# A change to a kernel

A Trainium2 kernel in raw Bass. Each change is traced through the code before it is run; then its result is given, and at the end why.

## The inputs

From the reference program:

~~~python
kernel_name = 'mk_vit_tower_d4_tok_img512_r4_fbfe20'
~~~

The reference program's inputs, by name, type and shape:

~~~text
x: float32 [64, 3, 96, 96]
L0_tok_w: float32 [128, 768]
L0_tok_b: float32 [128]
L0_attn_w_qkv: float32 [384, 128]
L0_attn_w_proj: float32 [128, 128]
L0_attn_b_proj: float32 [128]
L0_attn_ln_gamma: float32 [128]
L0_attn_ln_beta: float32 [128]
L0_ffn_rw: float32 [7, 128]
L0_ffn_rb: float32 [7]
L0_ffn_w1: float32 [8, 128, 512]
L0_ffn_b1: float32 [8, 512]
L0_ffn_w2: float32 [8, 512, 128]
L0_ffn_b2: float32 [8, 128]
L1_attn_W_in: float32 [128, 772]
L1_attn_conv_w: float32 [512, 4]
L1_attn_conv_b: float32 [512]
L1_attn_dt_bias: float32 [4]
L1_attn_A_log: float32 [4]
L1_attn_D_skip: float32 [4]
L1_attn_gnorm_w: float32 [256]
L1_attn_W_out: float32 [256, 128]
L1_attn_n1_g: float32 [128]
L1_attn_n1_b: float32 [128]
L1_attn_ffn_w1: float32 [128, 512]
L1_attn_ffn_b1: float32 [512]
L1_attn_ffn_w2: float32 [512, 128]
L1_attn_ffn_b2: float32 [128]
L1_attn_n3_g: float32 [128]
L1_attn_n3_b: float32 [128]
L1_ffn_Wr: float32 [128, 8]
L1_ffn_br: float32 [8]
L1_ffn_W1: float32 [8, 128, 512]
L1_ffn_b1: float32 [8, 512]
L1_ffn_W2: float32 [8, 512, 128]
L1_ffn_b2: float32 [8, 128]
L2_attn_WQ: float32 [8, 128, 64]
L2_attn_WV: float32 [8, 128, 64]
L2_attn_WU: float32 [512, 128]
L2_ffn_Wg: float32 [128, 8]
L2_ffn_W1: float32 [8, 128, 256]
L2_ffn_b1: float32 [8, 256]
L2_ffn_W2: float32 [8, 256, 128]
L2_ffn_b2: float32 [8, 128]
L3_attn_wq: float32 [8, 64, 16]
L3_attn_wk: float32 [8, 64, 16]
L3_attn_wv: float32 [8, 64, 16]
L3_attn_wo: float32 [128, 512]
L3_attn_gamma: float32 [128]
L3_attn_beta: float32 [128]
L3_ffn_r_w1: float32 [128, 32]
L3_ffn_r_b1: float32 [32]
L3_ffn_r_w2: float32 [32, 3]
L3_ffn_r_b2: float32 [3]
L3_ffn_wq0: float32 [128, 128]
L3_ffn_wk0: float32 [128, 128]
L3_ffn_wv0: float32 [128, 128]
L3_ffn_wo0: float32 [128, 128]
L3_ffn_wq1: float32 [128, 128]
L3_ffn_wk1: float32 [128, 64]
L3_ffn_wv1: float32 [128, 64]
L3_ffn_wo1: float32 [128, 128]
L3_ffn_wq2: float32 [128, 128]
L3_ffn_wk2: float32 [128, 16]
L3_ffn_wv2: float32 [128, 16]
L3_ffn_wo2: float32 [128, 128]
~~~

## The kernel

This version passes the check below. Parts that the changes do not touch are left out, as marked.

~~~python
from contextlib import ExitStack, contextmanager
import numpy as np
import concourse.bass as bass
from concourse import mybir
F32 = mybir.dt.float32
BF16 = mybir.dt.bfloat16
ALU = mybir.AluOpType
ACT = mybir.ActivationFunctionType
AX = mybir.AxisListType.X
BATCH = 64
S = 36
D = 128
# ... lines 13 to 15 left out
P = TB * S
G = -(-BATCH // TB)
NH = 8
HD = 16
SLOT = 32
# ... lines 21 to 25 left out
    first = (depth + 2) // 2 * 2
# ... lines 27 to 33 left out
def live(t, k):
    return not isinstance(t, int) or 0 <= t - k < G
def at_least(eng, sem, value):
    if not isinstance(value, int) or value > 0:
        eng.wait_ge(sem, value)
class Shared:
    pass
class Weights:
    def __init__(self, wv, scale, wqk=None, wo=None, own=None, factors=None):
        self.wqk, self.wv, self.wo, self.scale, self.own, self.factors = wqk, wv, wo, scale, own, factors
# ... lines 44 to 48 left out
        def sem(name):
            made.append(ctx.enter_context(nc.semaphore(f"{prefix}_{name}")))
            return made[-1]
# ... lines 52 to 57 left out
def patch_phase(nc, m, io):
    with ExitStack() as ctx:
        sem = ctx.enter_context(semaphores(nc, "tok"))
        loaded = [sem(f"loaded{c}") for c in range(len(CHUNKS))]
        w_loaded = sem("w_loaded")
        proj_psum = sem("proj_psum")
        biased = sem("biased")
        turned = sem("turned")
        h_ready = sem("h_ready")
        pats = ctx.enter_context(nc.sbuf_tensor("pats", [128, KC, G * P], F32))
        tokw = ctx.enter_context(nc.sbuf_tensor("tokw", [128, KC * D], F32))
        bload = ctx.enter_context(nc.sbuf_tensor("bload", list(io["bconst"].shape), F32))
        hT = ctx.enter_context(nc.sbuf_tensor("tok_hT", [128, 2, QUAD * P], F32))
        block = ctx.enter_context(nc.Block())
        @block.sync
        def _(sp):
            sp.dma_start(m.const[:, :], io["const"]).then_inc(w_loaded, 16)
            sp.dma_start(tokw[:, :], io["tokw"]).then_inc(w_loaded, 16)
            for n, (c, k) in enumerate(CHUNKS):
                sp.dma_start(pats[:, :, c * P:(c + k) * P], io["patches"][:, :, c * P:(c + k) * P]).then_inc(loaded[n], 16)
        @block.tensor
        def _(pe):
            pe.wait_ge(w_loaded, 80)
            def project(n):
                c, k = CHUNKS[n]
                pe.wait_ge(loaded[n], 16)
                at_least(pe, biased, n - 1)
                for kc in range(KC):
                    mm = pe.matmul(m.bank[n % 2][:, 0:k * P], tokw[:, kc * D:(kc + 1) * D],
                                   pats[:, kc, c * P:(c + k) * P], start=(kc == 0), stop=(kc == KC - 1))
                mm.then_inc(proj_psum, 1)
            def turn(n):
                c, k = CHUNKS[n]
                pe.wait_ge(biased, n + 1)
                at_least(pe, h_ready, n - 1)
                for g in range(k):
                    mm = pe.transpose(m.bank[2 + n % 2][0:P, g * D:(g + 1) * D],
                                      hT[:, n % 2, g * P:(g + 1) * P], m.ident[:, :])
                mm.then_inc(turned, 1)
            project(0)
            for n in range(1, len(CHUNKS)):
                project(n)
                turn(n - 1)
            turn(len(CHUNKS) - 1)
        @block.scalar
        def _(act):
            act.dma_start(m.cols[:, :], io["cols"]).then_inc(w_loaded, 16)
            act.dma_start(m.rows[:, :], io["rows"]).then_inc(w_loaded, 16)
            act.dma_start(bload[:, :], io["bconst"]).then_inc(w_loaded, 16)
            act.wait_ge(w_loaded, 80)
            act.activation(m.bconst[:, :], bload[:, :], ACT.Copy)
            for n, (c, k) in enumerate(CHUNKS):
                act.wait_ge(proj_psum, n + 1)
                at_least(act, turned, n - 1)
                act.activation(hT[:, n % 2, 0:k * P], m.bank[n % 2][:, 0:k * P], ACT.Identity,
                               bias=m.col("tok_b")).then_inc(biased, 1)
        @block.vector
        def _(dve):
            for n, (c, k) in enumerate(CHUNKS):
                dve.wait_ge(turned, n + 1)
                dve.tensor_copy(m.H[:, c * D:(c + k) * D], m.bank[2 + n % 2][0:P, 0:k * D]).then_inc(h_ready, 1)
            dve.wait_ge(h_ready, len(CHUNKS))
def attention_phase(nc, m, name, w, hd=HD, nx=1, ending="add", masks=False):
    row = SLOT if hd == HD else hd
    heads_tile = 128 // row
    tiles = NH // heads_tile
    rounds = 2 * tiles // 4
    head_at = [n % tiles * heads_tile + n // tiles for n in range(NH)]
    post_norm = ending == "post_norm"
    depth = 7 if post_norm else 6
    with ExitStack() as ctx:
        sem = ctx.enter_context(semaphores(nc, name))
        sb = lambda s, shape, dt=F32: ctx.enter_context(nc.sbuf_tensor(f"{name}_{s}", shape, dt))
        w_loaded = sem("w_loaded")
        stat_chain = sem("stat_chain")
        var_eps = sem("var_eps")
        rstd_ready = sem("rstd_ready")
        xbase = sem("xbase")
        xn_ready = sem("xn_ready")
        xt_psum = sem("xt_psum")
        xt_ready = sem("xt_ready")
        qk_psum = sem("qk_psum")
        qk_ready = sem("qk_ready")
        v_psum = sem("v_psum")
# ... lines 142 to 157 stand in the diff
        wo = sb("wo", [128, tiles, nx * D])
        bn6 = sb("bn6", [P, 2, 6])
        mv = sb("mv", [P, 2, 2])
        ve = sb("ve", [P, 2, 1])
        rstd = sb("rstd", [P, 2, 1])
        xn = sb("xn", [P, 2, nx, D])
# ... lines 164 to 174 stand in the diff
            f_wk, f_wq, f_same = f_in[:, 0:128], f_in[:, 128:384], f_in[:, 384:640]
            f_wv = lambda c, tile: f_in[:, 640 + c * 256 + tile * 128:640 + c * 256 + (tile + 1) * 128]
            f_wo = lambda c: f_in[:, 1664 + c * 128:1664 + (c + 1) * 128]
            fold_psum = sem("fold_psum")
            folded = sem("folded")
        if masks:
            xb = sb("xb", [P, D])
        if post_norm:
            xres_ready = sem("xres_ready")
            post_stats = sem("post_stats")
            post_eps = sem("post_eps")
            post_rstd = sem("post_rstd")
            post_normed = sem("post_normed")
            post_scaled = sem("post_scaled")
            h_done = sem("h_done")
            yt = sb("yt", [P, 2, D])
            bnb = sb("bnb", [P, 2, 6])
            mvb = sb("mvb", [P, 2, 2])
            veb = sb("veb", [P, 2, 1])
            rstdb = sb("rstdb", [P, 2, 1])
        xbank, obank, ptbank, sbank = m.bank[0], m.bank[2], m.bank[3], m.quad_bank
        qkbank = [m.bank[1], m.quad_bank[:, 2, :]][0:rounds]
        o_at = obank[:, 0:tiles * P]
        z_at = obank[:, tiles * P:2 * tiles * P] if 2 * tiles * P <= 512 else m.quad_bank[:, 3, 0:tiles * P]
        scores = sbank[0:P, 0:heads_tile, 0:tiles * P].rearrange("p b (s j) -> p b s j", s=tiles)
        block = ctx.enter_context(nc.Block())
        @block.sync
        def _(sp):
            if not w.fold:
                sp.dma_start(wqk[:, :, :], w.wqk).then_inc(w_loaded, 16)
                sp.dma_start(wo[:, :, :], w.wo).then_inc(w_loaded, 16)
            else:
                sp.dma_start(wqk[:, 0, 0:256], w.own).then_inc(w_loaded, 16)
                sp.dma_start(f_in[:, :], w.factors).then_inc(w_loaded, 16)
            sp.dma_start(wv[:, :, :], w.wv).then_inc(w_loaded, 16)
        @block.gpsimd
        def _(pool):
            def step(t, par):
                q = 1 - par
                if live(t, 0):
                    g = t
                    pool.wait_ge(stat_chain, g * 2 + 2)
                    at_least(pool, rstd_ready, g)
                    pool.tensor_tensor(ve[:, par, :], mv[:, par, 1:2], m.eps[0:P, :], ALU.add).then_inc(var_eps, 1)
                    pool.wait_ge(var_eps, g + 1)
                    at_least(pool, xn_ready, (g - 1) * nx)
                    pool.tensor_tensor(rstd[:, par, :], ve[:, par, :], m.mhalf[0:P, :], ALU.pow).then_inc(rstd_ready, 1)
                if post_norm and live(t, 1):
                    g = t - 1
                    pool.wait_ge(xn_ready, g + 1)
                    pool.tensor_tensor(m.XN[:, bass.ts(g, D)], xn[:, q, 0, :], m.row("a0_b_proj"), ALU.add).then_inc(xres_ready, 1)
                if post_norm and live(t, 6):
                    g = t - 6
                    pool.wait_ge(post_normed, g + 1)
                    pool.tensor_tensor(yt[:, par, :], yt[:, par, :], m.row("a0_gamma"), ALU.mult).then_inc(post_scaled, 1)
                    pool.wait_ge(post_scaled, g * 2 + 1)
                    pool.tensor_tensor(yt[:, par, :], yt[:, par, :], m.row("a0_beta"), ALU.add).then_inc(post_scaled, 1)
                    pool.wait_ge(post_scaled, g * 2 + 2)
                    h = m.H[:, bass.ts(g, D)]
                    pool.tensor_tensor(h, h, yt[:, par, :], ALU.add).then_inc(h_done, 1)
                if post_norm and live(t, 5):
                    g = t - 5
                    pool.wait_ge(post_stats, g * 2 + 2)
                    pool.tensor_tensor(veb[:, q, :], mvb[:, q, 1:2], m.eps[0:P, :], ALU.add).then_inc(post_eps, 1)
                    pool.wait_ge(post_eps, g + 1)
                    pool.tensor_tensor(rstdb[:, q, :], veb[:, q, :], m.mhalf[0:P, :], ALU.pow).then_inc(post_rstd, 1)
            steps(pool, step, depth)
        @block.tensor
        def _(pe):
            pe.wait_ge(w_loaded, 48)
            if w.fold:
                pe.matmul(m.bank[0][:, 0:256], f_wk, f_wq, start=True, stop=True).then_inc(fold_psum, 1)
                for tile in range(tiles):
                    for c in range(4):
                        mm = pe.matmul(m.bank[1][:, tile * 128:(tile + 1) * 128], f_wv(c, tile), f_wo(c), start=(c == 0), stop=(c == 3))
                mm.then_inc(fold_psum, 1)
                pe.wait_ge(folded, 2)
            pe.wait_ge(pads_set, 1)
            def probabilities(g, q, half):
                pe.wait_ge(exps, g * 2 + (half + 1))
                at_least(pe, pt_ready, g * 2 + half)
                for n in range(4 * half, 4 * half + 4):
                    mm = pe.transpose(ptbank[0:P, n % 4 * P:(n % 4 + 1) * P], E[:, q, n, :], m.ident[0:P, 0:P])
                mm.then_inc(pt_psum, 1)
            def queries_keys(g, par, r):
                at_least(pe, qk_ready, g * rounds + (r - (rounds - 1)))
                for n in range(4):
                    for x in range(nx):
                        c = (4 * r + n) * 128
                        mm = pe.matmul(qkbank[r][:, n * P:(n + 1) * P], wqk[:, x, c:c + 128],
                                       xT[:, par, x, :], start=(x == 0), stop=(x == nx - 1))
                mm.then_inc(qk_psum, 1)
            def step(t, par):
                q = 1 - par
# ... lines 269 to 275 stand in the diff
                    for tile in range(tiles):
                        for b in range(heads_tile):
                            mm = pe.matmul(sbank[0:P, b, tile * P:(tile + 1) * P], qk[row * b:row * b + hd, q, tile, :],
                                           qk[row * b:row * b + hd, q, tiles + tile, :], start=False, stop=(tile == tiles - 1),
                                           skip_group_check=True)
                    mm.then_inc(s_psum, 1)
                if live(t, 4):
                    probabilities(t - 4, par, 0)
                if live(t, 2):
                    g = t - 2
                    pe.wait_ge(xn_ready, g * nx + nx)
                    at_least(pe, v_ready, g - 1)
                    for x in range(nx):
                        mm = pe.transpose(xbank[:, x * P:(x + 1) * P], xn[:, par, x, :], m.ident[0:P, 0:P])
                    mm.then_inc(xt_psum, 1)
                if live(t, 5):
                    g = t - 5
                    pe.wait_ge(o_done, g + 1)
                    if live(t, 2):
                        pe.wait_ge(xt_ready, g + 4)
                    elif live(t, 4):
                        pe.wait_ge(v_ready, g + 2)
                    for tile in range(tiles):
                        o = oT[:, tile * P:(tile + 1) * P]
                        if ending == "channels":
                            mm = pe.matmul(xbank[:, 0:P], wo[:, tile, :], o, start=(tile == 0), stop=(tile == tiles - 1))
                        else:
                            mm = pe.matmul(xbank[0:P, 0:nx * D], o, wo[:, tile, :], start=(tile == 0), stop=(tile == tiles - 1))
                    mm.then_inc(y_psum, 1)
                if live(t, 4):
                    probabilities(t - 4, par, 1)
                if live(t, 2):
                    pe.wait_ge(xt_ready, t - 2 + 1)
                    queries_keys(t - 2, par, 0)
                if live(t, 3):
                    g = t - 3
                    if live(t, 5):
                        pe.wait_ge(y_done, g - 1)
                    elif live(t, 2):
                        pe.wait_ge(xt_ready, g + 2)
                    for x in range(nx):
                        mm = pe.matmul(xbank[0:P, 0:NH * hd], xT[:, q, x, :], wv[:, x, :], start=(x == 0), stop=(x == nx - 1))
                    mm.then_inc(v_psum, 1)
                if live(t, 2) and rounds == 2:
                    queries_keys(t - 2, par, 1)
                if live(t, 4):
                    g = t - 4
                    pe.wait_ge(pt_ready, g * 2 + 2)
# ... lines 324 to 335 stand in the diff
        def _(act):
            act.wait_ge(pads_set, 1)
            def turned(g, par, half):
                act.wait_ge(pt_psum, g * 2 + half + 1)
                at_least(act, o_psum, g - 1)
# ... lines 341 to 349 stand in the diff
                act.activation(qk[:, par, 4 * r:4 * r + 4, :].rearrange("p n j -> p (n j)"), qkbank[r][:, 0:4 * P],
                               ACT.Copy).then_inc(qk_ready, 1)
            def step(t, par):
                q = 1 - par
                if live(t, 4):
                    turned(t - 4, par, 0)
                if live(t, 2):
                    g = t - 2
                    act.wait_ge(xt_psum, g + 1)
                    at_least(act, v_psum, g - 1)
                    act.activation(xT[:, par, :, :].rearrange("p x j -> p (x j)"), xbank[:, 0:nx * P], ACT.Copy).then_inc(xt_ready, 1)
                if live(t, 3):
                    exponentials(t - 3, q, 0)
                if live(t, 4):
                    turned(t - 4, par, 1)
                if live(t, 3):
                    exponentials(t - 3, q, 1)
                if live(t, 2):
                    queries_keys(t - 2, par, 0)
                if live(t, 3):
                    g = t - 3
                    act.wait_ge(v_psum, g + 1)
                    at_least(act, o_psum, g - 1)
                    act.activation(v[:, q, :, 0:hd], xbank[0:P, 0:NH * hd].rearrange("p (n c) -> p n c", n=NH),
                                   ACT.Copy).then_inc(v_ready, 1)
                if live(t, 2) and rounds == 2:
                    queries_keys(t - 2, par, 1)
            steps(act, step, depth)
        @block.vector
        def _(dve):
            if w.fold:
                dve.wait_ge(fold_psum, 1)
                dve.wait_ge(w_loaded, 48)
                dve.tensor_tensor(wqk[:, 0, 256:512], m.bank[0][:, 0:256], f_same, ALU.mult).then_inc(folded, 1)
                dve.wait_ge(fold_psum, 2)
# ... lines 385 to 407 stand in the diff
                    h = m.H[:, bass.ts(g, D)]
                    if masks:
                        for x in range(nx):
                            if x:
                                dve.wait_ge(y_sum, g * (nx - 1) + x)
                            dve.scalar_tensor_tensor(out=h, in0=xbank[0:P, x * D:(x + 1) * D], scalar=m.MSK[:, bass.ds(g * nx + x, 1)],
                                                     in1=h, op0=ALU.mult, op1=ALU.add).then_inc(y_sum if x < nx - 1 else y_done, 1)
                    elif ending == "add":
                        dve.tensor_tensor(h, h, xbank[0:P, 0:D], ALU.add).then_inc(y_done, 1)
                    elif ending == "channels":
                        dve.tensor_copy(m.YT[:, bass.ts(g, P)], xbank[:, 0:P]).then_inc(y_done, 1)
                    else:
                        dve.wait_ge(xres_ready, g + 1)
                        at_least(dve, h_done, g - 1)
                        dve.tensor_tensor(yt[:, q, :], m.XN[:, bass.ts(g, D)], xbank[0:P, 0:D], ALU.add).then_inc(y_done, 1)
                if live(t, 1):
                    g = t - 1
                    dve.wait_ge(rstd_ready, g + 1)
                    at_least(dve, xt_psum, g - 1)
                    if post_norm:
                        at_least(dve, xres_ready, g - 1)
                    x0 = xb[:, :] if masks else xn[:, q, 0, :]
                    if masks:
                        at_least(dve, xn_ready, g * nx)
                    dve.tensor_scalar(x0, m.H[:, bass.ts(g, D)], mv[:, q, 0:1], rstd[:, q, :],
                                      ALU.subtract, ALU.mult).then_inc(xbase if masks else xn_ready, 1)
                    if masks:
                        dve.wait_ge(xbase, g + 1)
                        for x in range(nx):
                            dve.tensor_scalar(xn[:, q, x, :], xb[:, :], m.MSK[:, bass.ds(g * nx + x, 1)], None,
                                              ALU.mult).then_inc(xn_ready, 1)
                if post_norm and live(t, 6):
                    g = t - 6
                    dve.wait_ge(post_rstd, g + 1)
                    dve.tensor_scalar(yt[:, par, :], yt[:, par, :], mvb[:, par, 0:1], rstdb[:, par, :],
                                      ALU.subtract, ALU.mult).then_inc(post_normed, 1)
                if live(t, 0):
                    g = t
                    at_least(dve, var_eps, g - 1)
                    at_least(dve, xn_ready, (g - 1) * nx)
                    dve.bn_stats(bn6[:, par, :], m.H[:, bass.ts(g, D)]).then_inc(stat_chain, 1)
                    dve.drain()
                    dve.bn_aggr(mv[:, par, :], bn6[:, par, :]).then_inc(stat_chain, 1)
                if post_norm and live(t, 5):
                    g = t - 5
                    dve.wait_ge(y_done, g + 1)
# ... lines 454 to 467 stand in the diff
    with ExitStack() as ctx:
        sem = ctx.enter_context(semaphores(nc, name))
        sb = lambda s, shape, dt=F32: ctx.enter_context(nc.sbuf_tensor(f"{name}_{s}", shape, dt))
        w_loaded = sem("w_loaded")
        stat_chain = sem("stat_chain")
        var_eps = sem("var_eps")
        rstd_ready = sem("rstd_ready")
        xn_ready = sem("xn_ready")
        xt_psum = sem("xt_psum")
        xt_ready = sem("xt_ready")
        kept = sem("kept")
        lg_psum = sem("lg_psum")
        lg_ready = sem("lg_ready")
        mean_ready = sem("mean_ready")
        bn6 = sb("bn6", [P, 2, 6])
        mv = sb("mv", [P, 2, 2])
        ve = sb("ve", [P, 2, 1])
        rstd = sb("rstd", [P, 2, 1])
        xn = sb("xn", [P, 2, D])
        xT = sb("xT", [128, 2, P])
        wr = sb("wr", [128, width]) if router is not None else None
        keeps = 2 if keep else 1
        block = ctx.enter_context(nc.Block())
        @block.sync
        def _(sp):
            if router is not None:
                sp.dma_start(wr[:, :], router).then_inc(w_loaded, 16)
        @block.gpsimd
        def _(pool):
            def step(t, par):
                q = 1 - par
                if live(t, 0):
                    g = t
                    pool.wait_ge(stat_chain, g * 2 + 2)
                    at_least(pool, rstd_ready, g)
                    pool.tensor_tensor(ve[:, par, :], mv[:, par, 1:2], m.eps[0:P, :], ALU.add).then_inc(var_eps, 1)
                    pool.wait_ge(var_eps, g + 1)
                    at_least(pool, xn_ready, g - 1)
                    pool.tensor_tensor(rstd[:, par, :], ve[:, par, :], m.mhalf[0:P, :], ALU.pow).then_inc(rstd_ready, 1)
                if live(t, 2):
                    g = t - 2
                    pool.wait_ge(xt_ready, g + 1)
                    pool.tensor_copy(m.XT[:, bass.ts(g, P)], xT[:, par, :]).then_inc(kept, 1)
                    if keep:
                        pool.tensor_copy(m.XN[:, bass.ts(g, D)], xn[:, par, :]).then_inc(kept, 1)
            steps(pool, step, 3)
        @block.tensor
        def _(pe):
            if router is not None:
                pe.wait_ge(w_loaded, 16)
            def step(t, par):
                q = 1 - par
                if live(t, 1):
                    g = t - 1
                    pe.wait_ge(xn_ready, g + 1)
                    at_least(pe, xt_ready, g - 1)
                    pe.transpose(m.bank[q][:, 0:P], xn[:, q, :], m.ident[0:P, 0:P]).then_inc(xt_psum, 1)
                if router is not None and live(t, 2):
                    g = t - 2
                    pe.wait_ge(xt_ready, g + 1)
                    at_least(pe, lg_ready, g - 1)
                    pe.matmul(m.bank[2 + par][0:P, 0:width], xT[:, par, :], wr[:, :], start=True, stop=True).then_inc(lg_psum, 1)
            steps(pe, step, 3)
        @block.scalar
        def _(act):
            def step(t, par):
                q = 1 - par
                if live(t, 1):
                    g = t - 1
                    act.wait_ge(xt_psum, g + 1)
                    at_least(act, kept, (g - 1) * keeps)
                    if router is not None:
                        at_least(act, lg_psum, g - 1)
                    if means:
                        at_least(act, mean_ready, g - 1)
                    act.activation(xT[:, q, :], m.bank[q][:, 0:P], ACT.Copy).then_inc(xt_ready, 1)
            steps(act, step, 3)
        @block.vector
        def _(dve):
            def step(t, par):
# ... lines 548 to 555 left out
                if live(t, 1):
# ... lines 557 to 561 left out
                    dve.tensor_scalar(xn[:, q, :], m.H[:, bass.ts(g, D)], mv[:, q, 0:1], rstd[:, q, :],
                                      ALU.subtract, ALU.mult).then_inc(xn_ready, 1)
                if live(t, 2):
                    g = t - 2
                    if router is not None:
                        dve.wait_ge(lg_psum, g + 1)
                        dve.tensor_tensor(m.LG[:, bass.ts(g, width)], m.bank[2 + par][0:P, 0:width], bias, ALU.add).then_inc(lg_ready, 1)
                    if means:
                        dve.wait_ge(xt_ready, g + 1)
                        dve.tensor_reduce(m.MEANS[:, bass.ds(g * TB, TB)], xT[:, par, :].rearrange("p (b s) -> p b s", s=S),
                                          AX, ALU.add).then_inc(mean_ready, 1)
# ... lines 573 to 582 left out
        sem = ctx.enter_context(semaphores(nc, name))
# ... lines 584 to 604 left out
def first_best(dve, m, then, dst, src, tmp, top, shape):
    w = shape[-1]
    then(dve.tensor_reduce(top, src, AX, ALU.max))
    then(dve.tensor_tensor(tmp, src, top.unsqueeze(2).broadcast_to(shape), ALU.is_ge))
    then(dve.tensor_tensor(tmp, tmp, m.rank[0:shape[0], 0:w].unsqueeze(1).broadcast_to(shape), ALU.mult))
    then(dve.tensor_reduce(top, tmp, AX, ALU.max))
    then(dve.tensor_tensor(dst, tmp, top.unsqueeze(2).broadcast_to(shape), ALU.is_equal))
def best_gates(nc, m, name, best):
    with ExitStack() as ctx:
        sb = lambda s, shape: ctx.enter_context(nc.sbuf_tensor(f"{name}_{s}", shape, F32))
        sem = ctx.enter_context(semaphores(nc, name))
        own = sem("chain")
        exped = sem("exped")
        shifted = sem("shifted")
        top, tot = sb("top", [P, G]), sb("tot", [P, G])
        pr, one, two, tmp = (sb(s, [P, G, 8]) for s in ("pr", "one", "two", "tmp"))
# ... lines 621 to 624 left out
        wide = lambda x: x[:, :].unsqueeze(2).broadcast_to(shape)
        @block.scalar
        def _(act):
            act.wait_ge(shifted, 1)
            act.activation(pr[:, :, :].rearrange("p g e -> p (g e)"), pr[:, :, :].rearrange("p g e -> p (g e)"), ACT.Exp).then_inc(exped, 1)
        @block.vector
        def _(dve):
            then = chained(dve, own)
            then(dve.tensor_reduce(top[:, :], lg, AX, ALU.max))
            dve.tensor_tensor(pr[:, :, :], lg, wide(top), ALU.subtract).then_inc(shifted, 1)
            dve.wait_ge(exped, 1)
            then(dve.tensor_reduce(tot[:, :], pr[:, :, :], AX, ALU.add))
            then(dve.reciprocal(tot[:, :], tot[:, :]))
            then(dve.tensor_tensor(pr[:, :, :], pr[:, :, :], wide(tot), ALU.mult))
            first_best(dve, m, then, one[:, :, :], pr[:, :, :], tmp[:, :, :], top[:, :], shape)
            if best == 1:
                then(dve.tensor_tensor(pr[:, :, :], pr[:, :, :], one[:, :, :], ALU.mult))
                then(dve.tensor_reduce(top[:, :], pr[:, :, :], AX, ALU.max))
                then(dve.reciprocal(tot[:, :], top[:, :]))
                then(dve.tensor_tensor(top[:, :], top[:, :], tot[:, :], ALU.mult))
                then(dve.tensor_tensor(gate, one[:, :, :], wide(top), ALU.mult))
            else:
                then(dve.scalar_tensor_tensor(out=two[:, :, :], in0=one[:, :, :], scalar=-2.0, in1=pr[:, :, :], op0=ALU.mult, op1=ALU.add))
                first_best(dve, m, then, two[:, :, :], two[:, :, :], tmp[:, :, :], top[:, :], shape)
                then(dve.tensor_tensor(one[:, :, :], one[:, :, :], two[:, :, :], ALU.add))
                then(dve.tensor_tensor(gate, pr[:, :, :], one[:, :, :], ALU.mult))
def experts_phase(nc, m, name, w1, w2, b1, func, experts, chunks, b2=None, dst=None):
    nb = len(CHUNKS)
    before = 0 if b2 is None else G
    with ExitStack() as ctx:
        sem = ctx.enter_context(semaphores(nc, name))
        sb = lambda s, shape, dt=F32: ctx.enter_context(nc.sbuf_tensor(f"{name}_{s}", shape, dt))
# ... lines 657 to 699 left out
        def _(pe):
            if b2 is not None:
                pe.wait_ge(b_loaded, 16)
            def bias_step(t, par):
                q = 1 - par
                if live(t, 0):
                    pe.wait_ge(gs_ready, t + 1)
                    at_least(pe, gt_ready, t)
                    pe.transpose(m.bank[2][0:8, 0:P], gs[:, par, :], m.ident[0:P, 0:P]).then_inc(gt_psum, 1)
# ... lines 709 to 715 left out
            def expert(e, j, u):
# ... lines 717 to 724 left out
                def down(n):
# ... lines 726 to 731 left out
                    for g in range(k):
                        for c in range(chunks):
                            mm = pe.matmul(m.bank[n % 2][0:P, g * D:(g + 1) * D], hid[:, n % 2, c, g * P:(g + 1) * P],
                                           w2s[:, u, c * 128:(c + 1) * 128], start=(c == 0), stop=(c == chunks - 1))
                    mm.then_inc(y_psum, 1)
# ... lines 737 to 749 left out
        def _(act):
# ... lines 751 to 757 left out
            def expert(e, j, u):
                act.wait_ge(loaded[u], (j + 1) * 48)
                for n, (c0, k) in enumerate(CHUNKS):
                    for c in range(chunks):
# ... lines 762 to 764 left out
                        act.activation(hid[:, n % 2, c, 0:k * P], m.quad_bank[:, (n * chunks + c) % 4, 0:k * P], func,
                                       bias=b1s[:, u, c:c + 1]).then_inc(hid_ready, 1)
# ... lines 767 to 807 left out
def time_steps(nc, m):
    with ExitStack() as ctx:
        sb = lambda s, shape: ctx.enter_context(nc.sbuf_tensor(f"dt_{s}", shape, F32))
        sem = ctx.enter_context(semaphores(nc, "dt"))
# ... lines 812 to 818 left out
        def _(act):
            act.activation(a[:, :], m.small("A_log"), ACT.Exp).then_inc(exped, 1)
            act.wait_ge(absolute, 1)
            act.activation(u[:, :], r[:, :], ACT.Exp, scale=-1.0).then_inc(exped, 1)
        @block.vector
        def _(dve):
# ... lines 825 to 828 left out
            then(dve.reciprocal(q[:, :], q[:, :]))
# ... lines 830 to 837 left out
            then(dve.scalar_tensor_tensor(out=m.DTA[:, :].rearrange("p (g e) -> p g e", e=8), in0=m.DT[:, :].rearrange("p (g e) -> p g e", e=8),
                                          scalar=-1.0, in1=a[:, :].unsqueeze(1).broadcast_to([P, G, 8]), op0=ALU.mult, op1=ALU.mult))
def state_space_phase(nc, m, io):
    with ExitStack() as ctx:
        sem = ctx.enter_context(semaphores(nc, "ss"))
        sb = lambda s, shape, dt=F32: ctx.enter_context(nc.sbuf_tensor(f"ss_{s}", shape, dt))
# ... lines 844 to 869 left out
        o_psum = sem("o_psum")
# ... lines 871 to 881 left out
        half = sb("half", [128, 20])
# ... lines 883 to 893 left out
        M = sb("M", [P, 2, NS, P])
# ... lines 895 to 916 left out
        def _(pool):
            def step(t, par):
# ... lines 919 to 923 left out
                if live(t, 5):
# ... lines 925 to 927 left out
                    pool.tensor_tensor(tt[:, q, :], yt[:, q, :], m.row("n1_g"), ALU.mult).then_inc(scaled, 1)
                    pool.wait_ge(scaled, g * 3 + 1)
                    pool.tensor_tensor(tt[:, q, :], tt[:, q, :], m.row("n1_b"), ALU.add).then_inc(scaled, 1)
                    pool.wait_ge(scaled, g * 3 + 2)
                    pool.tensor_tensor(m.T[:, bass.ts(g, D)], tt[:, q, :], m.row("ffn_b2"), ALU.add).then_inc(scaled, 1)
# ... lines 933 to 951 left out
        def _(pe):
            pe.wait_ge(w_loaded, 64)
            pe.wait_ge(prepared, 3)
            def step(t, par):
                q = 1 - par
                if live(t, 0):
                    g = t
                    at_least(pe, padded, g)
                    for c in range(4):
                        mm = pe.matmul(m.bank[2][:, c * P:(c + 1) * P], win[:, (2 + c) * 128:(3 + c) * 128],
                                       m.XT[:, bass.ts(g, P)], start=True, stop=True)
                    mm.then_inc(xbc_psum, 1)
                if live(t, 2):
# ... lines 965 to 971 left out
                    for c in range(2):
                        pe.transpose(m.bank[3][0:P, c * 128:(c + 1) * 128], sx[:, par, c, :], m.ident[:, :])
# ... lines 974 to 977 left out
                if live(t, 4):
# ... lines 979 to 981 left out
                    for c in range(2):
                        mm = pe.transpose(m.bank[0][:, c * P:(c + 1) * P], yz[:, par, c * 128:(c + 1) * 128], m.ident[0:P, 0:P])
                    mm.then_inc(yt_psum, 1)
                if live(t, 3):
# ... lines 986 to 989 left out
                    for n in range(NS):
                        cols = slice(n * 64, (n + 1) * 64)
                        pe.matmul(y_bank[0:P, cols], dI[:, n, :], xc[:, q, cols], start=True, stop=False, skip_group_check=True)
                        mm = pe.matmul(y_bank[0:P, cols], M[:, q, n, :], xdt[:, q, cols], start=False, stop=True, skip_group_check=True)
                    mm.then_inc(y_psum, 1)
                if live(t, 4):
# ... lines 996 to 998 left out
                    for c in range(2):
                        mm = pe.matmul(o_bank[0:P, 0:D], yT[:, c * P:(c + 1) * P], wout[:, c, :], start=(c == 0), stop=(c == 1))
                    mm.then_inc(o_psum, 1)
                if live(t, 6):
# ... lines 1003 to 1005 left out
                    pe.transpose(t_bank[:, 0:P], tt[:, par, :], m.ident[0:P, 0:P]).then_inc(t_psum, 1)
            steps(pe, step, depth)
        @block.scalar
        def _(act):
            act.wait_ge(prepared, 3)
            def step(t, par):
# ... lines 1012 to 1023 left out
                if live(t, 2):
# ... lines 1025 to 1027 left out
                    act.activation(L[:, :, :].rearrange("p n j -> p (n j)"), seg_bank[0:P, 0:NS * P], ACT.Exp).then_inc(decay, 1)
# ... lines 1029 to 1033 left out
                    act.activation(zs[:, par, :], m.bank[1][0:P, 0:CW], ACT.Tanh, scale=0.5).then_inc(z_tanh, 1)
                if live(t, 4):
                    g = t - 4
                    act.wait_ge(yt_psum, g + 1)
                    at_least(act, o_psum, g)
                    act.activation(yT[:, :], m.bank[0][:, 0:2 * P], ACT.Copy).then_inc(yt_ready, 1)
                if live(t, 3):
# ... lines 1041 to 1044 left out
                    act.activation(sq[:, :], yz[:, q, :], ACT.Square, accum_out=ssq[:, q, :]).then_inc(ssq_ready, 1)
# ... lines 1046 to 1051 left out
        def _(dve):
            dve.wait_ge(w_loaded, 64)
            dve.memset(xp[:, :, :, 0:TAPS - 1].rearrange("p a b k -> p (a b) k"), 0.0).then_inc(prepared, 1)
            dve.tensor_scalar(half[:, :], ch[:, 0:20], 0.5, None, ALU.mult).then_inc(prepared, 1)
            for c in range(2):
                dve.tensor_scalar(wout[:, c, :], wout[:, c, :], ch[:, 20 + c:21 + c], None, ALU.mult)
            for n in range(NS):
                ins = dve.tensor_scalar(dI[:, n, :], m.ident[0:P, 0:P], drow[:, n:n + 1], None, ALU.mult)
            ins.then_inc(prepared, 1)
            dve.wait_ge(prepared, 3)
            def step(t, par):
                q = 1 - par
                if live(t, 1):
# ... lines 1065 to 1068 left out
                    for k in range(TAPS):
                        for c in range(4):
                            x = xp[:, q, c * TB:(c + 1) * TB, k:k + S]
                            y = cv[:, q, c, :].rearrange("p (b s) -> p b s", s=S)
                            tap = half[:, c * TAPS + k:c * TAPS + k + 1]
                            if k == 0:
                                dve.tensor_scalar(y, x, tap, half[:, 16 + c:17 + c], ALU.mult, ALU.add).then_inc(conv, 1)
# ... lines 1076 to 1079 left out
                    dve.tensor_tensor(cum[:, q, :, :], m.upto.unsqueeze(1).broadcast_to([P, NS, P]),
                                      m.DTA[:, bass.ds(g * 8, NS)].unsqueeze(2).broadcast_to([P, NS, P]), ALU.mult).then_inc(cum_ready, 1)
                if live(t, 2):
# ... lines 1083 to 1087 left out
                    dve.tensor_tensor(xdt[:, par, :].rearrange("p (n c) -> p n c", n=NS), xc[:, par, 0:CW].rearrange("p (n c) -> p n c", n=NS),
                                      m.DT[:, bass.ds(g * 8, NS)].unsqueeze(2).broadcast_to([P, NS, 64]), ALU.mult).then_inc(xdt_ready, 1)
                    dve.wait_ge(decay, g + 1)
                    dve.wait_ge(masked, g + 1)
                    dve.tensor_tensor(M[:, par, :, :], L[:, :, :], cbm[:, :].unsqueeze(1).broadcast_to([P, NS, P]), ALU.mult).then_inc(mix_ready, 1)
# ... lines 1093 to 1095 left out
                if live(t, 5):
                    g = t - 5
                    dve.wait_ge(rstd_ready, g + 1)
                    dve.tensor_scalar(yt[:, q, :], yt[:, q, :], mv[:, q, 0:1], rstd[:, q, :], ALU.subtract, ALU.mult).then_inc(normed, 1)
# ... lines 1100 to 1113 left out
                if live(t, 4):
                    g = t - 4
                    dve.wait_ge(o_psum, g + 1)
# ... lines 1117 to 1127 left out
def close_phase(nc, m):
    with ExitStack() as ctx:
        sem = ctx.enter_context(semaphores(nc, "cl"))
        sb = lambda s, shape: ctx.enter_context(nc.sbuf_tensor(f"cl_{s}", shape, F32))
# ... lines 1132 to 1135 left out
        def _(pool):
            def step(t, par):
# ... lines 1138 to 1145 left out
                if live(t, 1):
                    g = t - 1
                    pool.wait_ge(normed, g + 1)
                    pool.tensor_tensor(tt[:, q, :], tt[:, q, :], m.row("n3_g"), ALU.mult).then_inc(scaled, 1)
                    pool.wait_ge(scaled, g + 1)
                    pool.tensor_tensor(m.T[:, bass.ts(g, D)], tt[:, q, :], m.row("n3_b"), ALU.add).then_inc(h_done, 1)
            steps(pool, step, 3)
        @block.vector
        def _(dve):
            def step(t, par):
# ... lines 1156 to 1163 left out
                if live(t, 1):
# ... lines 1165 to 1167 left out
                    dve.tensor_scalar(tt[:, q, :], m.T[:, bass.ts(g, D)], mv[:, q, 0:1], rstd[:, q, :], ALU.subtract, ALU.mult).then_inc(normed, 1)
# ... lines 1169 to 1174 left out
def batch_norm_phase(nc, m):
# ... lines 1176 to 1179 left out
    part = real // parts
    with ExitStack() as ctx:
        sem = ctx.enter_context(semaphores(nc, "bn"))
        sb = lambda s, shape: ctx.enter_context(nc.sbuf_tensor(f"bn_{s}", shape, F32))
# ... lines 1184 to 1192 left out
        scale, shift = sb("scale", [128, 1]), sb("shift", [128, 1])
# ... lines 1194 to 1201 left out
        def _(pe):
            for n, (c, k) in enumerate(CHUNKS):
                pe.wait_ge(relued, n + 1)
                at_least(pe, h_ready, n - 1)
                for g in range(k):
                    mm = pe.transpose(m.bank[n % 2][0:P, g * D:(g + 1) * D], m.YT[:, (c + g) * P:(c + g + 1) * P], m.ident[:, :])
                mm.then_inc(turned, 1)
        @block.scalar
        def _(act):
            act.wait_ge(affine_ready, 1)
            for n, (c, k) in enumerate(CHUNKS):
                y = m.YT[:, c * P:(c + k) * P]
                act.activation(y, y, ACT.Relu, scale=scale[:, :], bias=shift[:, :]).then_inc(relued, 1)
        @block.vector
        def _(dve):
            for n in range(parts):
                dve.bn_stats(bn6[:, n, :], m.YT[:, n * part:(n + 1) * part])
# ... lines 1219 to 1222 left out
            then(dve.tensor_tensor(scale[:, :], m.col("bn_gamma"), rstd[:, :], ALU.mult))
            then(dve.tensor_tensor(shift[:, :], mv[:, 0:1], scale[:, :], ALU.mult))
            dve.tensor_tensor(shift[:, :], m.col("bn_beta"), shift[:, :], ALU.subtract).then_inc(affine_ready, 1)
# ... lines 1226 to 1231 left out
def routes_phase(nc, m, io):
    B = G * TB
    with ExitStack() as ctx:
        sem = ctx.enter_context(semaphores(nc, "rt"))
        sb = lambda s, shape: ctx.enter_context(nc.sbuf_tensor(f"rt_{s}", shape, F32))
# ... lines 1237 to 1239 left out
        shifted = sem("shifted")
# ... lines 1241 to 1245 left out
        lg, pr, one, tmp = (sb(n, [B, 1, SETS]) for n in ("lg", "pr", "one", "tmp"))
        top, tot = sb("top", [B, 1]), sb("tot", [B, 1])
        spread = sb("spread", [B, G, SETS])
        block = ctx.enter_context(nc.Block())
        wide = lambda x: x[:, :].unsqueeze(2).broadcast_to([B, 1, SETS])
# ... lines 1251 to 1263 left out
        def _(act):
            act.wait_ge(psum, 1)
            act.activation(hid[:, :], m.bank[0][:, 0:B], ACT.Relu, scale=1.0 / S, bias=rw[:, 128:129]).then_inc(hid_ready, 1)
            act.wait_ge(shifted, 1)
            act.activation(pr[:, 0, :], lg[:, 0, :], ACT.Exp).then_inc(exped, 1)
        @block.vector
        def _(dve):
# ... lines 1271 to 1274 left out
            then(dve.tensor_reduce(top[:, :], lg[:, :, :], AX, ALU.max))
            dve.tensor_tensor(lg[:, :, :], lg[:, :, :], wide(top), ALU.subtract).then_inc(shifted, 1)
            dve.wait_ge(exped, 1)
            then(dve.tensor_reduce(tot[:, :], pr[:, :, :], AX, ALU.add))
            then(dve.reciprocal(tot[:, :], tot[:, :]))
            then(dve.tensor_tensor(pr[:, :, :], pr[:, :, :], wide(tot), ALU.mult))
            first_best(dve, m, then, one[:, :, :], pr[:, :, :], tmp[:, :, :], top[:, :], [B, 1, SETS])
            dve.tensor_tensor(spread[:, :, :], rw[0:B, 137 + P:137 + P + G].unsqueeze(2).broadcast_to([B, G, SETS]),
                              one[:, :, :].broadcast_to([B, G, SETS]), ALU.mult).then_inc(spread_ready, 1)
# ... lines 1284 to 1288 left out
def build(nc, io, out):
    with ExitStack() as ctx:
        m = Shared()
        m.bank = [ctx.enter_context(nc.psum_tensor(f"bank{b}", [128, 512], F32)) for b in range(4)]
        m.quad_bank = ctx.enter_context(nc.psum_tensor("quad_bank", [128, 4, 512], F32))
        m.H = ctx.enter_context(nc.sbuf_tensor("H", [P, G * D], F32))
        m.const = ctx.enter_context(nc.sbuf_tensor("const", list(io["const"].shape), F32))
        m.cols = ctx.enter_context(nc.sbuf_tensor("cols", list(io["cols"].shape), F32))
# ... lines 1297 to 1299 left out
        m.row = lambda n: m.rows[:, ROWS.index(n) * D:(ROWS.index(n) + 1) * D]
        m.small = lambda n, w=8: m.row("small")[:, SMALL[n]:SMALL[n] + w]
# ... lines 1302 to 1305 left out
        m.ident = m.const[:, 0:128]
# ... lines 1307 to 1314 left out
        m.YT = ctx.enter_context(nc.sbuf_tensor("YT", [128, G * P], F32))
# ... lines 1316 to 1319 left out
        m.col = lambda n: m.cols[:, COLS.index(n):COLS.index(n) + 1]
# ... lines 1321 to 1367 left out
def laid_out(a):
# ... lines 1369 to 1392 left out
    r["rows"] = np.broadcast_to(np.concatenate(rows), (P, sum(x.size for x in rows)))
# ... lines 1394 to 1423 left out
    r["ss_drow"] = np.broadcast_to(a["L1_attn_D_skip"], (P, NS))
# ... lines 1425 to 1438 left out
    same = np.kron(np.eye(NH, dtype=f), np.ones((HD, HD), f))
    wvb = np.zeros((4, 2, 64, NH, SLOT), f)
    for h in range(NH):
# ... lines 1442 to 1454 left out
    heads = lambda w: w.reshape(128, -1, HD).repeat(NH * HD // w.shape[1], axis=1).reshape(128, 128)
# ... lines 1456 to 1471 left out
~~~

## The check

Each version is built for the chip and then run in the instruction-level simulator with its race detector on. The run must end, and the outputs must be finite and agree with the reference within bounds. A version can fail by a data race, a semaphore race, a deadlock, NaN or inf, wrong values, a read of memory that it has not written, or a refusal by the build. The simulator fills memory that was never written with NaN and refuses most reads of bytes that still belong to an earlier tile.

## Change 1, to the kernel above

~~~diff
--- before.py
+++ after.py
@@ -142,16 +142,18 @@
         v_ready = sem("v_ready")
         s_psum = sem("s_psum")
         max_ready = sem("max_ready")
-        shifted = sem("shifted")
+        shift_ready = sem("shift_ready")
         exps = sem("exps")
         pt_psum = sem("pt_psum")
         pt_ready = sem("pt_ready")
+        rec_ready = sem("rec_ready")
+        recs_ready = sem("recs_ready")
         o_psum = sem("o_psum")
-        rec_ready = sem("rec_ready")
         o_done = sem("o_done")
         y_psum = sem("y_psum")
         y_sum = sem("y_sum")
         y_done = sem("y_done")
+        o_read = sem("o_read")
         pads_set = sem("pads_set")
         wqk = sb("wqk", [128, nx, 2 * tiles * 128])
         wv = sb("wv", [128, nx, NH * hd])
@@ -164,11 +166,14 @@
         xT = sb("xT", [128, 2, nx, P])
         qk = sb("qk", [128, 2, 2 * tiles, P])
         v = sb("v", [P, 2, NH, row])
-        ones = sb("ones", [P, row])
-        mx = sb("mx", [P, 2, NH])
+        mx = sb("mx", [P, NH])
+        shift = sb("shift", [P, 2, NH])
+        total = sb("total", [P, 2, NH])
         E = sb("E", [P, 2, NH, P])
         pT = sb("pT", [P, 2, NH, P])
-        rec = sb("rec", [128, tiles * P])
+        rec = sb("rec", [P, NH])
+        recs = sb("recs", [P, 2, NH, row])
+        recT = sb("recT", [128, tiles * P])
         oT = sb("oT", [128, tiles * P])
         if w.fold:
             f_in = sb("f_in", [128, 128 + 256 + 256 + 4 * 256 + 4 * 128])
@@ -269,7 +274,7 @@
                 if live(t, 3):
                     g = t - 3
                     pe.wait_ge(qk_ready, g * rounds + rounds)
-                    at_least(pe, shifted, g * 2)
+                    at_least(pe, exps, g * 2)
                     for b in range(heads_tile):
                         pe.matmul(sbank[0:P, b, 0:tiles * P], m.img[row * b:row * b + TB, :],
                                   m.not_img[row * b:row * b + TB, 0:tiles * P], start=True, stop=False, skip_group_check=True)
@@ -324,12 +329,15 @@
                     pe.wait_ge(v_ready, g + 1)
                     at_least(pe, o_done, g)
                     for tile in range(tiles):
-                        for to_sums in (False, True):
-                            for r in range(heads_tile):
-                                h = tile * heads_tile + r
-                                mm = pe.matmul((z_at if to_sums else o_at)[row * r:row * (r + 1), tile * P:(tile + 1) * P],
-                                               ones[:, :] if to_sums else v[:, par, h, :], pT[:, par, head_at.index(h), :],
-                                               start=True, stop=True)
+                        for r in range(heads_tile):
+                            h = tile * heads_tile + r
+                            pe.matmul(o_at[row * r:row * (r + 1), tile * P:(tile + 1) * P], v[:, par, h, :],
+                                      pT[:, par, head_at.index(h), :], start=True, stop=True)
+                    pe.wait_ge(recs_ready, g + 1)
+                    for tile in range(tiles):
+                        mm = pe.matmul(z_at[:, tile * P:(tile + 1) * P],
+                                       recs[:, par, tile * heads_tile:(tile + 1) * heads_tile, :].rearrange("p n c -> p (n c)"),
+                                       m.ident[0:P, 0:P], start=True, stop=True)
                     mm.then_inc(o_psum, 1)
             steps(pe, step, depth)
         @block.scalar
@@ -341,9 +349,13 @@
                 act.activation(pT[:, par, 4 * half:4 * half + 4, :].rearrange("p n j -> p (n j)"),
                                ptbank[0:P, 0:4 * P], ACT.Copy).then_inc(pt_ready, 1)
             def exponentials(g, q, half):
-                act.wait_ge(shifted, g * 2 + half + 1)
-                e = E[:, q, 4 * half:4 * half + 4, :].rearrange("p n j -> p (n j)")
-                act.activation(e, e, ACT.Exp, scale=w.scale).then_inc(exps, 1)
+                act.wait_ge(shift_ready, g * 2 + half + 1)
+                at_least(act, pt_psum, (g - 1) * 2)
+                at_least(act, rec_ready, g - 1)
+                for n in range(4 * half, 4 * half + 4):
+                    e = act.activation(E[:, q, n, :], scores[:, n // tiles, n % tiles, :], ACT.Exp, scale=w.scale,
+                                       bias=shift[:, q, n:n + 1], accum_out=total[:, q, n:n + 1])
+                e.then_inc(exps, 1)
             def queries_keys(g, par, r):
                 act.wait_ge(qk_psum, g * rounds + r + 1)
                 at_least(act, s_psum, g - 1)
@@ -385,23 +397,21 @@
                 dve.tensor_copy(wo[:, :, :].rearrange("p t d -> p (t d)"), m.bank[1][:, 0:tiles * 128]).then_inc(folded, 1)
             if row > hd:
                 dve.memset(v[:, :, :, hd:row].rearrange("p a n c -> p (a n) c"), 0.0)
-            dve.memset(ones[:, :], 1.0)
             dve.drain().then_inc(pads_set, 1)
             def step(t, par):
                 q = 1 - par
                 if live(t, 3):
                     g = t - 3
                     dve.wait_ge(s_psum, g + 1)
-                    at_least(dve, pt_psum, (g - 1) * 2)
                     for half in range(2):
-                        at_least(dve, shifted, (g - 1) * 2)
                         banks = heads_tile // 2
-                        part = scores[:, banks * half:banks * (half + 1), :, :]
-                        top = mx[:, q, 4 * half:4 * half + 4].rearrange("p (b s) -> p b s", s=tiles)
-                        dve.tensor_reduce(top, part, AX, ALU.max).then_inc(max_ready, 1)
+                        top = mx[:, 4 * half:4 * half + 4]
+                        at_least(dve, shift_ready, g * 2 - 1 + half)
+                        dve.tensor_reduce(top.rearrange("p (b s) -> p b s", s=tiles),
+                                          scores[:, banks * half:banks * (half + 1), :, :], AX, ALU.max).then_inc(max_ready, 1)
                         dve.wait_ge(max_ready, g * 2 + half + 1)
-                        dve.tensor_tensor(E[:, q, 4 * half:4 * half + 4, :].rearrange("p (b s) j -> p b s j", s=tiles), part,
-                                          top.unsqueeze(3).broadcast_to([P, banks, tiles, P]), ALU.subtract).then_inc(shifted, 1)
+                        at_least(dve, exps, (g - 1) * 2)
+                        dve.tensor_scalar(shift[:, q, 4 * half:4 * half + 4], top, -w.scale, None, ALU.mult).then_inc(shift_ready, 1)
                 if live(t, 5):
                     g = t - 5
                     dve.wait_ge(y_psum, g + 1)
@@ -454,14 +464,24 @@
                     dve.bn_stats(bnb[:, q, :], yt[:, q, :]).then_inc(post_stats, 1)
                     dve.drain()
                     dve.bn_aggr(mvb[:, q, :], bnb[:, q, :]).then_inc(post_stats, 1)
+                if live(t, 3):
+                    g = t - 3
+                    dve.wait_ge(exps, g * 2 + 2)
+                    at_least(dve, recs_ready, g)
+                    dve.reciprocal(rec[:, :], total[:, q, :]).then_inc(rec_ready, 1)
+                    dve.wait_ge(rec_ready, g + 1)
+                    at_least(dve, o_psum, g - 1)
+                    dve.tensor_copy(recs[:, q, :, :].rearrange("p (t r) c -> p t r c", t=tiles),
+                                    rec[:, :].rearrange("p (r t) -> p t r", t=tiles).unsqueeze(3)
+                                    .broadcast_to([P, tiles, heads_tile, row])).then_inc(recs_ready, 1)
                 if live(t, 4):
                     g = t - 4
                     dve.wait_ge(o_psum, g + 1)
                     at_least(dve, o_done, g)
-                    dve.reciprocal(rec[:, :], z_at).then_inc(rec_ready, 1)
-                    dve.wait_ge(rec_ready, g + 1)
+                    dve.tensor_copy(recT[:, :], z_at).then_inc(o_read, 1)
+                    dve.wait_ge(o_read, g + 1)
                     at_least(dve, y_psum, g)
-                    dve.tensor_tensor(oT[:, :], o_at, rec[:, :], ALU.mult).then_inc(o_done, 1)
+                    dve.tensor_tensor(oT[:, :], o_at, recT[:, :], ALU.mult).then_inc(o_done, 1)
             steps(dve, step, depth)
             dve.wait_ge(y_done, G)
 def prepare_phase(nc, m, name, router=None, bias=None, width=8, keep=False, means=False):
~~~

### Trace

1. The diff, hunk by hunk.
 - Semaphores: `shifted` becomes `shift_ready`; `recs_ready` and `o_read` are new; `rec_ready` moves.
 - Buffers: `ones` goes. `mx` becomes single, [P, NH]. `shift`, `total`, `rec` [P, NH], `recs` [P, 2, NH, row] and `recT` [128, tiles*P] are declared.
 - PE scores: the wait on `shifted` becomes a wait on `exps`, value g*2.
 - PE output: the sums through `ones` become `z_at` matmuls of `recs` against `m.ident`, behind `recs_ready`.
 - ACT: each head's Exp reads PSUM `scores`, with bias `shift` and `accum_out` `total`.
 - DVE: the memset of `ones` goes, and subtraction into `E` becomes a small `tensor_scalar` into `shift`.
 - DVE: a new block builds `rec` and `recs`. The last block copies `z_at` to `recT` instead of inverting it.

2. Shapes and head order. For hd = 16, row = 32, so heads_tile = 4, tiles = 2 and rounds = 1. `head_at` maps n to n%2*4 + n//2, giving 0, 4, 1, 5, 2, 6, 3, 7. ACT reads `scores[:, n // tiles, n % tiles, :]`: bank n//2, tile n%2. PE put head tile*4+b at bank b, tile `tile`, so entry n is head n%2*4 + n//2, the same. The reduce writes `top` as (b s), index b*2+s = n, so `shift[:, q, n:n + 1]` belongs to entry n. `total` also has index n. In `recs`, the source view is "p (r t) -> p t r", n = r*tiles+t, and the target is "(t r)", index t*4+r, the head number. For n = 3: r = 1, t = 1, slot 5, and head_at[3] = 5. The indices agree.

3. Is the sum matmul the right product? The stationary operand `recs[:, par, tile*4:(tile+1)*4, :]` is [P, 128], and the moving operand `m.ident[0:P, 0:P]` is [P, P]. The product lhsT.T @ rhs gives out[(r c), j] = recs[j, head, c] = 1/total of query j, on rows row*r to row*r+31. `o_at` holds head r on those rows with column j as query. So `o_at * recT` is the normalised output. For row = hd = 64, heads_tile*row is still 128. Values match softmax: exp(scale*s - scale*max) over its row sum. The maximum itself contributes 1, so `total` is not zero.

4. Operand rules. The ACT input is PSUM, the output is SBUF, and bias and accumulator are [P, 1] columns; the passing `accum_out=ssq[:, q, :]` has the same form. `-w.scale` is an immediate if `w.scale` is a number; its construction is left out. The DVE product `o_at` by `recT` has one PSUM input, which is why `z_at` is copied first. The `recs` copy has three free dims, as the removed subtraction had. All these operands start at partition 0.

5. Do `start=True` writes to `z_at` harm `o_at` in bank 2? For hd = 16, `o_at` is columns 0 to tiles*P and `z_at` follows it. The PSUM page of the Trainium skill says `first_mm` clears bits and not data. Every `o_at` matmul is a finished single-instruction group, so nothing accumulates afterwards. The products survive.

6. Score bank reuse. PE step t, g = t-3, has `at_least(pe, exps, g * 2)`: both halves of g-1 have been exponentiated. Those followed `shift_ready`, which followed `max_ready`, so DVE's reads ended too. For g = 0 the wait is skipped and the banks have no attention reader; for g = 10 it asks 20. Can DVE and ACT meet in a bank? Half 0 on ACT reads banks 0 and 1 after shift 0, while DVE reduces banks 2 and 3. Half 1 on ACT waits for `g * 2 + 2`, after that reduce. With heads_tile = 2, halves are bank 0 and bank 1. No shared bank in either layout.

7. Slots of the softmax buffers.
 - `mx`: half 0 waits `shift_ready >= 2g-1`, the half 0 shift of g-1; half 1 waits 2g. Each slice's reader has finished.
 - `shift[q]`: the write waits `exps >= (g-1)*2`, so group g-2, the slot's former owner, has been read.
 - `E[q]`: ACT waits `pt_psum >= (g-1)*2`, so both transposes of g-2 are done.
 - `total[q]`: ACT waits `rec_ready >= g-1`, the reciprocal of g-2. DVE reads after `exps >= 2g+2`. Only the fourth Exp of each half increments, but ScalarE's queue is strict FIFO, and that increment follows the other three.
 - `rec`: its write waits `recs_ready >= g`, the copy of g-1; the copy waits `rec_ready >= g+1`.
 - `recs[q]`: the write waits `o_psum >= g-1`, so PE finished group g-2. PE reads after `recs_ready >= g+1`, at slot `par` for g = t-4, which is parity q of step t-1. It matches.
 - `recT`: the write waits `o_done >= g`, the product of g-1; the product waits `o_read >= g+1`.
 Every cross-engine and same-engine dependency there has its own wait.

8. `z_at` and `o_at` reuse: PE waits `o_done >= g` before its first output matmul. That product read `o_at` of g-1 and came after the `z_at` copy through `o_read`. The late `recs_ready` wait sits after this one, so it opens no gap.

9. Could the new waits form a cycle? Take step t = 10.
 - PE's scores of 7 want `exps` 14, from ACT step 9.
 - DVE reduces 7 after `s_psum` 8, then produces shifts and proceeds through y of 5, xn of 9 and stats of 10.
 - DVE then waits `exps` 16 for group 7. ACT reaches that after turned(6, 0), xT of 8, exponentials(7, 0), and turned(6, 1).
 - turned(6, 1) needs PE's probabilities(6, 1), after the y matmul of 5. That needs `o_done` 6, from DVE step 9, and `xt_ready` 9, produced by ACT before exponentials.
 - ACT's `rec_ready` 6 is from DVE step 8.
 - PE's output of 6 needs `recs_ready` 7, from DVE step 9.
 - PE's v of 7 needs `y_done` 6, before DVE's long wait.
 - DVE then waits `o_psum` 7, which PE reaches with nothing further from DVE.
 No cycle appears.

10. The ends. At t = 3, g = 0, all the older-group waits are at most zero and skipped. The first `recs_ready` wait on PE comes at t = 4, and DVE gave it at t = 3. At the last group g = G-1, DVE forms `recs` at t = G+2 and PE uses it at t = G+3; all live tests share the same ranges. The body of `steps` is left out, and the loop values are linear in t.

11. Removed pieces. `ones` has no remaining printed reader. `dve.drain().then_inc(pads_set, 1)` remains, even where row == hd. DVE's former `pt_psum` wait protected `E`, and has moved to ACT. Space growth is about 2 KiB for row 32 or 4 KiB for row 64 per partition, mostly `recs`; the total cannot be formed.

12. Weighing. No failure was found in values, order or progress. The riskiest new access is ACT's reuse of `total` while DVE may still read it, closed by `at_least(act, rec_ready, g - 1)`. What remains uncertain is the unseen loop helper and weight construction. The forecast is that the version passes.

Verdict before the run: it passes the check (chance of passing: 90 in 100).

### Result

The version passed the check.

## Why change 1 passed

A near version was refused by the build:

~~~text
AssertionError: tensor_tensor: in0 and in1 cannot both be in PSUM; an instruction reads at most one non-scalar input from PSUM (copy one to SBUF first)
  line 388, in attention_phase: @block.vector
  line 480, in _: steps(dve, step, depth)
  line 28, in steps: step(t, t % 2)
  line 479, in step: dve.tensor_tensor(oT[:, :], o_at, z_at, ALU.mult).then_inc(o_done, 1)
~~~

From that version to this one:

~~~diff
--- before.py
+++ after.py
@@ -154,4 +154,5 @@
         y_sum = sem("y_sum")
         y_done = sem("y_done")
+        o_read = sem("o_read")
         pads_set = sem("pads_set")
         wqk = sb("wqk", [128, nx, 2 * tiles * 128])
@@ -173,4 +174,5 @@
         rec = sb("rec", [P, NH])
         recs = sb("recs", [P, 2, NH, row])
+        recT = sb("recT", [128, tiles * P])
         oT = sb("oT", [128, tiles * P])
         if w.fold:
@@ -476,6 +478,9 @@
                     g = t - 4
                     dve.wait_ge(o_psum, g + 1)
+                    at_least(dve, o_done, g)
+                    dve.tensor_copy(recT[:, :], z_at).then_inc(o_read, 1)
+                    dve.wait_ge(o_read, g + 1)
                     at_least(dve, y_psum, g)
-                    dve.tensor_tensor(oT[:, :], o_at, z_at, ALU.mult).then_inc(o_done, 1)
+                    dve.tensor_tensor(oT[:, :], o_at, recT[:, :], ALU.mult).then_inc(o_done, 1)
             steps(dve, step, depth)
             dve.wait_ge(y_done, G)
~~~

The place where the near version broke is the final product on the Vector engine. Both the unnormalised output `o_at` and the spread reciprocals `z_at` are written by matmuls, so both lie in PSUM. The near version multiplied them directly, `dve.tensor_tensor(oT[:, :], o_at, z_at, ALU.mult)`, and the build refused it: "an instruction reads at most one non-scalar input from PSUM". That rule comes from the message, and the Trainium skill's PSUM page states it too. It adds that trn2 reads a second PSUM input as zeros and reports no error.

This version evacuates one operand first: `dve.tensor_copy(recT[:, :], z_at).then_inc(o_read, 1)`. It waits `o_read` at g + 1, then multiplies `o_at` by `recT[:, :]`, leaving one PSUM input. The kernel before the change also had a single one, because its reciprocal wrote `rec` into SBUF. Moving the reciprocal before the matmul removed that evacuation as a side effect.

The added buffer needs its own order, and has it. `at_least(dve, o_done, g)` keeps the copy for g behind the product for g-1, the last reader of `recT`. The `o_read` wait keeps the product behind the copy. The next output matmuls wait `o_done`, so they follow both PSUM reads.

The trace in hindsight. Step 4 decided it: it notes that the product has one PSUM input, "which is why `z_at` is copied first", exactly what the near version lacked. Step 7 closes the `recT` reuse with `o_done` and `o_read`, and step 8 the PSUM reuse. Step 12 ranked the reuse of `total` as riskiest instead; its wait `rec_ready >= g-1` does cover the reciprocal of g-2. Step 10 rested on the left-out body of `steps`; the message prints `step(t, t % 2)`, which supports the parities used. The pass settles, for the checker, the unseen loop bounds and that `-w.scale` is a usable operand. No run on a chip is shown.

To carry over. When a reciprocal or other SBUF-writing step is moved ahead of a matmul, recount the non-scalar PSUM inputs of the Vector instruction that consumes the result: it may take only one, and a copy added to satisfy this needs its filling and its reuse ordered.
